# Selective scan: the skip term D·x moves into the Y accumulation on the tensor engine, and the Y evacuation moves from the vector engine to the scalar engine

A Trainium2 kernel in raw Bass, reviewed for correctness before it was run.

## The reference

~~~python
import numpy as np
import jax
import jax.numpy as jnp
def _softmax(x, axis=-1):
    return jax.nn.softmax(x, axis=axis)
def _gelu(x):
    return jax.nn.gelu(x, approximate=True)
def _silu(x):
    return jax.nn.silu(x)
def _sigmoid(x):
    return jax.nn.sigmoid(x)
def _layernorm(x, axis=-1, eps=1e-05):
    m = jnp.mean(x, axis=axis, keepdims=True)
    v = jnp.var(x, axis=axis, keepdims=True)
    return (x - m) / jnp.sqrt(v + eps)
def _scatter_add(tgt, idx, src, axis=0):
    return tgt.at[idx].add(src)
def _segment_sum(src, seg, n):
    return jax.ops.segment_sum(src, seg, n)
kernel_name = 'mk_conv_attn_hybrid_d2_conv_nhwc768_r2_c5be90'
def setup_inputs(seed: int=0):
    np.random.seed(seed)
    _w = jnp.asarray
    def _rec_inputs():
        import jax
        import jax.numpy as jnp
        _gk = jax.random.key(seed)
        x = -0.0004039 + 1 * jax.random.normal(jax.random.fold_in(_gk, 1), (4, 32, 32, 384), jnp.float32)
        return x
    x = _rec_inputs()
    def _L0_conv_setup():
        import jax, jax.numpy as jnp
        import numpy as np
        B_, H_, W_, DM = (4, 32, 32, 384)
        DI = int(0.5 * DM)
        N = 16
        R = -(-DM // 16)
        K = 4
        def selective_scan(xs, dts, As, Bs, Cs, Dsk):
            u = jnp.moveaxis(xs, -1, 0)
            d = jnp.moveaxis(dts, -1, 0)
            Bt = jnp.moveaxis(Bs, -1, 0)
            Ct = jnp.moveaxis(Cs, -1, 0)
            def step(h, inp):
                u_t, d_t, B_t, C_t = inp
                dA = jnp.exp(d_t[..., None] * As)
                h = h * dA + (d_t * u_t)[..., None] * B_t[:, :, None, :]
                y = jnp.einsum('bkcn,bkn->bkc', h, C_t)
                return (h, y)
            h0 = jnp.zeros(u.shape[1:] + (As.shape[-1],), u.dtype)
            _, ys = jax.lax.scan(step, h0, (u, d, Bt, Ct))
            ys = jnp.moveaxis(ys, 0, -1)
            return ys + Dsk[None, :, :, None] * xs
        key = jax.random.key(seed)
        ks = jax.random.split(key, 8)
        s = lambda i, shape, sc=0.02: jax.random.normal(ks[i], shape, jnp.float32) * sc
        return dict(x=jax.random.normal(ks[0], (B_, H_, W_, DM), jnp.float32), in_proj_w=s(1, (2 * DI, DM)), conv_w=s(2, (DI, 1, 3, 3)), conv_b=jnp.zeros((DI,), jnp.float32), x_proj_w=s(3, (K, R + 2 * N, DI)), dt_projs_w=s(4, (K, DI, R)), dt_projs_b=s(5, (K, DI)), A_logs=jnp.log(jnp.tile(jnp.arange(1, N + 1, dtype=jnp.float32)[None, :], (K * DI, 1))), Ds=jnp.ones((K * DI,), jnp.float32), out_norm_g=jnp.ones((DI,), jnp.float32), out_norm_b=jnp.zeros((DI,), jnp.float32), out_proj_w=s(6, (DM, DI)))
    _L0_conv_all = _L0_conv_setup()
    _L0_conv_in = {k: v for k, v in _L0_conv_all.items() if k in ('in_proj_w', 'conv_w', 'conv_b', 'x_proj_w', 'dt_projs_w', 'dt_projs_b', 'A_logs', 'Ds', 'out_norm_g', 'out_norm_b', 'out_proj_w')}
    del _L0_conv_all
    def _L1_attn_setup():
        import jax, jax.numpy as jnp
        import numpy as np
        NUM_HEADS = 12
        key = jax.random.key(seed)
        k1, k2, k3 = jax.random.split(key, 3)
        B, N, C = (2, 2048, 384)
        x = jax.random.normal(k1, (B, N, C), dtype=jnp.float32)
        w_qkv = jax.random.normal(k2, (C, 3 * C), dtype=jnp.float32) * 0.02
        b_qkv = jnp.zeros((3 * C,), dtype=jnp.float32)
        w_proj = jax.random.normal(k3, (C, C), dtype=jnp.float32) * 0.02
        b_proj = jnp.zeros((C,), dtype=jnp.float32)
        return {'x': x, 'w_qkv': w_qkv, 'b_qkv': b_qkv, 'w_proj': w_proj, 'b_proj': b_proj}
    _L1_attn_all = _L1_attn_setup()
    _L1_attn_in = {k: v for k, v in _L1_attn_all.items() if k in ('w_qkv', 'b_qkv', 'w_proj', 'b_proj')}
    del _L1_attn_all
    def _L1_ffn_setup():
        import jax, jax.numpy as jnp
        import numpy as np
        import math
        SQRT_2_OVER_PI = math.sqrt(2.0 / math.pi)
        def gelu(x):
            return x * 0.5 * (1.0 + jnp.tanh(SQRT_2_OVER_PI * (x + 0.044715 * x * x * x)))
        key = jax.random.key(seed)
        ks = jax.random.split(key, 6)
        B, S, D, M, E = (8, 256, 384, 1536, 8)
        return {'x': jax.random.normal(ks[0], (B, S, D), dtype=jnp.float32), 'router_w': jax.random.normal(ks[1], (D, E), dtype=jnp.float32) * (1.0 / np.sqrt(D)), 'w1': jax.random.normal(ks[2], (E, D, M), dtype=jnp.float32) * (1.0 / np.sqrt(D)), 'b1': jax.random.normal(ks[3], (E, M), dtype=jnp.float32) * 1e-06, 'w2': jax.random.normal(ks[4], (E, M, D), dtype=jnp.float32) * (1.0 / np.sqrt(M)), 'b2': jax.random.normal(ks[5], (E, D), dtype=jnp.float32) * 1e-06}
    _L1_ffn_all = _L1_ffn_setup()
    _L1_ffn_in = {k: v for k, v in _L1_ffn_all.items() if k in ('router_w', 'w1', 'b1', 'w2', 'b2')}
    del _L1_ffn_all
    return {'x': x, 'L0_conv_in_proj_w': _L0_conv_in['in_proj_w'], 'L0_conv_conv_w': _L0_conv_in['conv_w'], 'L0_conv_conv_b': _L0_conv_in['conv_b'], 'L0_conv_x_proj_w': _L0_conv_in['x_proj_w'], 'L0_conv_dt_projs_w': _L0_conv_in['dt_projs_w'], 'L0_conv_dt_projs_b': _L0_conv_in['dt_projs_b'], 'L0_conv_A_logs': _L0_conv_in['A_logs'], 'L0_conv_Ds': _L0_conv_in['Ds'], 'L0_conv_out_norm_g': _L0_conv_in['out_norm_g'], 'L0_conv_out_norm_b': _L0_conv_in['out_norm_b'], 'L0_conv_out_proj_w': _L0_conv_in['out_proj_w'], 'L1_attn_w_qkv': _L1_attn_in['w_qkv'], 'L1_attn_b_qkv': _L1_attn_in['b_qkv'], 'L1_attn_w_proj': _L1_attn_in['w_proj'], 'L1_attn_b_proj': _L1_attn_in['b_proj'], 'L1_ffn_router_w': _L1_ffn_in['router_w'], 'L1_ffn_w1': _L1_ffn_in['w1'], 'L1_ffn_b1': _L1_ffn_in['b1'], 'L1_ffn_w2': _L1_ffn_in['w2'], 'L1_ffn_b2': _L1_ffn_in['b2']}
def reference(x, L0_conv_in_proj_w, L0_conv_conv_w, L0_conv_conv_b, L0_conv_x_proj_w, L0_conv_dt_projs_w, L0_conv_dt_projs_b, L0_conv_A_logs, L0_conv_Ds, L0_conv_out_norm_g, L0_conv_out_norm_b, L0_conv_out_proj_w, L1_attn_w_qkv, L1_attn_b_qkv, L1_attn_w_proj, L1_attn_b_proj, L1_ffn_router_w, L1_ffn_w1, L1_ffn_b1, L1_ffn_w2, L1_ffn_b2):
    import jax
    import jax.numpy as jnp
    def _L0_conv_ref(x, in_proj_w, conv_w, conv_b, x_proj_w, dt_projs_w, dt_projs_b, A_logs, Ds, out_norm_g, out_norm_b, out_proj_w):
        import jax, jax.numpy as jnp
        import numpy as np
        B_, H_, W_, DM = (4, 32, 32, 384)
        DI = int(0.5 * DM)
        N = 16
        R = -(-DM // 16)
        K = 4
        def selective_scan(xs, dts, As, Bs, Cs, Dsk):
            u = jnp.moveaxis(xs, -1, 0)
            d = jnp.moveaxis(dts, -1, 0)
            Bt = jnp.moveaxis(Bs, -1, 0)
            Ct = jnp.moveaxis(Cs, -1, 0)
            def step(h, inp):
                u_t, d_t, B_t, C_t = inp
                dA = jnp.exp(d_t[..., None] * As)
                h = h * dA + (d_t * u_t)[..., None] * B_t[:, :, None, :]
                y = jnp.einsum('bkcn,bkn->bkc', h, C_t)
                return (h, y)
            h0 = jnp.zeros(u.shape[1:] + (As.shape[-1],), u.dtype)
            _, ys = jax.lax.scan(step, h0, (u, d, Bt, Ct))
            ys = jnp.moveaxis(ys, 0, -1)
            return ys + Dsk[None, :, :, None] * xs
        B, H, W, _ = x.shape
        L = H * W
        xz = x @ in_proj_w.T
        xh, z = jnp.split(xz, 2, axis=-1)
        xc = jnp.transpose(xh, (0, 3, 1, 2))
        xc = jax.lax.conv_general_dilated(xc, conv_w, (1, 1), 'SAME', feature_group_count=DI)
        xc = jax.nn.silu(xc + conv_b[None, :, None, None])
        x_flat = xc.reshape(B, DI, L)
        x_t = jnp.transpose(xc, (0, 1, 3, 2)).reshape(B, DI, L)
        x_hwwh = jnp.stack([x_flat, x_t], 1)
        xs = jnp.concatenate([x_hwwh, jnp.flip(x_hwwh, -1)], 1)
        x_dbl = jnp.einsum('bkdl,kcd->bkcl', xs, x_proj_w)
        dts, Bs, Cs = jnp.split(x_dbl, [R, R + N], axis=2)
        dts = jnp.einsum('bkrl,kdr->bkdl', dts, dt_projs_w)
        dts = jax.nn.softplus(dts + dt_projs_b[None, :, :, None])
        As = -jnp.exp(A_logs).reshape(K, DI, N)
        out_y = selective_scan(xs, dts, As, Bs, Cs, Ds.reshape(K, DI))
        inv_y = jnp.flip(out_y[:, 2:4], -1)
        wh_y = jnp.transpose(out_y[:, 1].reshape(B, DI, W, H), (0, 1, 3, 2)).reshape(B, DI, L)
        invwh_y = jnp.transpose(inv_y[:, 1].reshape(B, DI, W, H), (0, 1, 3, 2)).reshape(B, DI, L)
        y = out_y[:, 0] + inv_y[:, 0] + wh_y + invwh_y
        y = jnp.transpose(y, (0, 2, 1)).reshape(B, H, W, DI)
        mu = y.mean(-1, keepdims=True)
        var = y.var(-1, keepdims=True)
        y = (y - mu) / jnp.sqrt(var + 1e-05) * out_norm_g + out_norm_b
        y = y * jax.nn.silu(z)
        return y @ out_proj_w.T
    def _L1_attn_ref(x, w_qkv, b_qkv, w_proj, b_proj):
        import jax, jax.numpy as jnp
        import numpy as np
        NUM_HEADS = 12
        B, N, C = x.shape
        H = NUM_HEADS
        D = C // H
        qkv = (x @ w_qkv + b_qkv).reshape(B, N, 3, H, D).transpose(2, 0, 3, 1, 4)
        q, k, v = (qkv[0], qkv[1], qkv[2])
        attn = jnp.einsum('bhnd,bhmd->bhnm', q, k) / jnp.sqrt(jnp.float32(D))
        out = jnp.einsum('bhnm,bhmd->bhnd', attn, v)
        out = out.transpose(0, 2, 1, 3).reshape(B, N, C)
        return out @ w_proj + b_proj
    def _L1_ffn_ref(x, router_w, w1, b1, w2, b2):
        import jax, jax.numpy as jnp
        import numpy as np
        import math
        SQRT_2_OVER_PI = math.sqrt(2.0 / math.pi)
        def gelu(x):
            return x * 0.5 * (1.0 + jnp.tanh(SQRT_2_OVER_PI * (x + 0.044715 * x * x * x)))
        B, S, D = x.shape
        E = router_w.shape[1]
        T = B * S
        C = T // E
        xf = x.reshape(T, D)
        router_logits = xf @ router_w
        router_probs = jax.nn.softmax(router_logits, axis=-1)
        expert_gate = jnp.max(router_probs, axis=-1)
        expert_index = jnp.argmax(router_probs, axis=-1)
        expert_mask = jax.nn.one_hot(expert_index, E, dtype=xf.dtype)
        position_in_expert = (jnp.cumsum(expert_mask, axis=0) * expert_mask).astype(jnp.int32)
        expert_mask = expert_mask * (position_in_expert < C).astype(xf.dtype)
        expert_mask_flat = jnp.sum(expert_mask, axis=-1)
        expert_gate = expert_gate * expert_mask_flat
        combine = (expert_gate * expert_mask_flat)[:, None, None] * jax.nn.one_hot(expert_index, E, dtype=xf.dtype)[:, :, None] * jax.nn.one_hot(position_in_expert, C, dtype=xf.dtype)
        dispatch = (combine != 0).astype(xf.dtype)
        expert_inputs = jnp.einsum('td,tec->ecd', xf, dispatch)
        h = gelu(jnp.einsum('ecd,edm->ecm', expert_inputs, w1) + b1[:, None, :])
        expert_outputs = gelu(jnp.einsum('ecm,emd->ecd', h, w2) + b2[:, None, :])
        out = jnp.einsum('ecd,tec->td', expert_outputs, combine)
        return out.reshape(B, S, D)
    def _gn(v, G=32, eps=1e-05):
        B_, H_, W_, C_ = v.shape
        g = v.reshape(B_, H_, W_, G, C_ // G)
        m = jnp.mean(g, axis=(1, 2, 4), keepdims=True)
        s = jnp.var(g, axis=(1, 2, 4), keepdims=True)
        return ((g - m) / jnp.sqrt(s + eps)).reshape(v.shape)
    def _ln_c(v, eps=1e-06):
        m = jnp.mean(v, axis=-1, keepdims=True)
        s = jnp.var(v, axis=-1, keepdims=True)
        return (v - m) / jnp.sqrt(s + eps)
    def _ln_t(v, eps=1e-05):
        m = jnp.mean(v, axis=-1, keepdims=True)
        s = jnp.var(v, axis=-1, keepdims=True)
        return (v - m) / jnp.sqrt(s + eps)
    def _to_tokens(v):
        B_, H_, W_, C_ = v.shape
        return v.reshape(B_, H_ * W_, C_)
    def _from_tokens(t, like):
        return t.reshape(like.shape)
    x = x + _L0_conv_ref(_gn(x), L0_conv_in_proj_w, L0_conv_conv_w, L0_conv_conv_b, L0_conv_x_proj_w, L0_conv_dt_projs_w, L0_conv_dt_projs_b, L0_conv_A_logs, L0_conv_Ds, L0_conv_out_norm_g, L0_conv_out_norm_b, L0_conv_out_proj_w)
    t = _to_tokens(x)
    t = t + _L1_attn_ref(_ln_t(t), L1_attn_w_qkv, L1_attn_b_qkv, L1_attn_w_proj, L1_attn_b_proj)
    t = t + _L1_ffn_ref(_ln_t(t), L1_ffn_router_w, L1_ffn_w1, L1_ffn_b1, L1_ffn_w2, L1_ffn_b2)
    x = _from_tokens(t, x)
    return x
_drawn_inputs = setup_inputs
def setup_inputs(seed=0):
    import zlib
    import numpy as np
    out = dict(_drawn_inputs(seed))
    spreads = {'L0_conv_conv_b': (0.0, 0.1),
     'L0_conv_Ds': (1.0, 0.6),
     'L0_conv_out_norm_g': (1.0, 0.6),
     'L0_conv_out_norm_b': (0.0, 0.724),
     'L1_attn_b_qkv': (0.0, 0.1),
     'L1_attn_b_proj': (0.0, 0.1)}
    factors = {'L0_conv_conv_w': 3.257,
     'L0_conv_x_proj_w': 64.0,
     'L0_conv_dt_projs_w': 64.0,
     'L0_conv_dt_projs_b': 195.129,
     'L0_conv_A_logs': 64.0,
     'L1_ffn_b1': 200.0,
     'L1_ffn_b2': 200.0}
    for name, (base, spread) in spreads.items():
        noise = np.random.default_rng([zlib.crc32(name.encode()), seed]).standard_normal(out[name].shape)
        drawn = base * np.exp(spread * noise) if base else spread * noise
        out[name] = jnp.asarray(drawn.astype(out[name].dtype))
    for name, factor in factors.items():
        out[name] = (out[name] * factor).astype(out[name].dtype)
    return out
~~~

## The kernel before

This version passed the check below.

Parts that the change does not touch are left out, as marked.

~~~python
from contextlib import ExitStack
import concourse.bass as bass
from concourse import mybir
ALU = mybir.AluOpType
ACT = mybir.ActivationFunctionType
AX = mybir.AxisListType
F32 = mybir.dt.float32
BF16 = mybir.dt.bfloat16
U32 = mybir.dt.uint32
B, HW, C, DI, N, R, K = 4, 32, 384, 192, 16, 24, 4
S = HW * HW
T = B * S
P = 128
CT = C // P
H2 = P // 2
J = DI // H2
NP = B // 2
NQ = NP * 2 * J
OJ = 2 * J
PART = 3
DR = 2 * R
SR = 2 * N
BR = PART * SR
UN = 2 * N
HALF = S // 2
HALVES = 2 * OJ
FETCH_AT = 5
RING = 8
DRING = 2
HRING = 8
LAG = 5
ON_POOL = (1, 4, 7, 10, 13)
LEAD = 4
XRING = 5
PADW = HW + 2
TAPS, PE_TAPS = 9, 4
FILLS = 3 * J
IN_P = 2 * J
MADE = 4
NT = T // P
TB = S // P
NH = 12
HD = C // NH
E, M = 8, 1536
MT = M // P
CAP = T // E
CPT = CAP // P
GRP = 32
A_LOG_MAX = 84.0
DROPPED = 100000.0
CW = C + 2
TURN_AT = 1
# ... lines 53 to 69 left out
POOL_UNITS = [u for u in range(UN) if u % N in ON_POOL]
VEC_UNITS = UN - len(POOL_UNITS)
assert VEC_UNITS % DRING == 0
FILL_ORDER = [("in", im, j) for im in range(2) for j in range(J)] + [("conv", 0, j) for j in range(J)]
# ... lines 74 to 105 left out
def hybrid_block_kernel(nc, a, out):
    with ExitStack() as ctx:
        def sem(name):
            return ctx.enter_context(nc.semaphore(name))
        bc_dram = nc.dram_tensor("bc_parts", (2 * NP, BR, 2, 2, S), BF16, kind="Internal").ap()
        dl_dram = nc.dram_tensor("delta", (2 * NQ, P, S), F32, kind="Internal").ap()
        du_dram = nc.dram_tensor("delta_x", (2 * NQ, P, S), F32, kind="Internal").ap()
        b_dram = nc.dram_tensor("b_rows", (2 * NP, 2, SR, S), F32, kind="Internal").ap()
        z_dram = nc.dram_tensor("z_scratch", (NP, P, J, S), F32, kind="Internal").ap()
        slot_in = nc.dram_tensor("slot_in", (E * CAP, CW), F32, kind="Internal").ap()
        tok_dram = nc.dram_tensor("tokens", (T, C), F32, kind="Internal").ap()
        COLS = 53200
        arena = ctx.enter_context(nc.sbuf_tensor("arena", [P, COLS], F32))
        ALWAYS = 3700
        XY = ALWAYS + NQ * S
        BCD = XY + 8 * S
        PRO = XY + 12 * S
# ... lines 123 to 141 left out
        bst, mv, chan = ra.take(B, CT, 2, 6), ra.take(B, CT, 2), ra.take(B, CT, 2)
        gst, gaff, caff = ra.take(B, 4), ra.take(B, 2), ra.take(B, CT, 2)
        xproj_w = ra.take(K, J, P)
        rest = ra.take(S)
        rw = Region(arena, PRO, COLS)
        z_sb, xpad, conv_diag = rw.take(J, S), rw.take(J, PADW, PADW), rw.take(J, PE_TAPS, P)
        tap_sum = rw.take(2, S)
        parts = rw.take(2, PART, S, dtype=BF16)
        rows = rw.take(2, S)
        MAKE = rw.at
        d_mk, u_mk = rw.take(MADE, S), rw.take(MADE, S)
        xt_far = Region(arena, MAKE, MAKE + 2 * CT * S).take(2, CT, S)
        blank = Region(arena, MAKE + 2 * CT * S, MAKE + 2 * MADE * S).take(CPT, CW)
        BLANK_FROM = 2 * CT - MADE
        w_mk = [xy[:, NQ - 2:NQ], tap_sum]
        rs = Region(arena, BCD, COLS)
        xin, decay = rs.take(XRING, S), rs.take(DRING, S)
        c_sb, hst = rs.take(RING, S), rs.take(HRING, S)
        tok = Region(arena, XY, XY + NT * C).take(NT, C)
        R4 = XY + NT * C
        r4 = Region(arena, R4, COLS)
        w_out, mean_w = r4.take(J, C), r4.take(P)
        z4, yt, ysq, yg, rst4 = r4.take(J, HALF), r4.take(J, HALF), r4.take(J, HALF), r4.take(J, HALF), r4.take(HALF)
        x2 = Region(arena, XY - NT * CW, XY).take(NT, CW)
        r5 = Region(arena, R4 + CT * M, COLS)
        xn5, xnT = r5.take(2, C + 1), r5.take(CT, S)
        w_kv, w_qT, w_p = r5.take(CT, 2 * C), r5.take(CT, C), r5.take(CT, C)
        bkv, head_mask, rt_w = r5.take(2, C), r5.take(C), r5.take(CT, E)
        x2T = r5.take(2, CT, P)
        gram, w_row = r5.take(CT, C + 1), r5.take(C)
        x2_cur = r5.take(TB, C)
        bd, w_eff = r5.take(CT, P), r5.take(CT, C)
        m_sb, xk = gram[:, :, 0:C], w_eff
        brow, bproj = r5.take(C), r5.take(C)
        bst5, mv5, rstd5 = r5.take(TB, 6), r5.take(TB, 2), r5.take(TB, 1)
        logit, hot, cpos, tot, run, rank8 = (r5.take(NT, E) for _ in range(6))
        tri = r5.take(P)
# ... lines 179 to 195 left out
        ps = ctx.enter_context(nc.psum_tensor("ps", [P, 8, 512], F32))
        def pair_of_banks(b):
            return ps[:, b:b + 2, :].rearrange("p b c -> p (b c)")
        FILL_PS = [pair_of_banks(0), pair_of_banks(2)]
        DT_PS = [pair_of_banks(4), pair_of_banks(6)]
        def fill_slot(what, a, j):
            return FILL_PS[FILL_ORDER.index((what, a, j)) % 2]
        B_PS = [pair_of_banks(0), pair_of_banks(2)]
        C_PS, Y_PS = pair_of_banks(4), pair_of_banks(6)
        OP_PAIR, OP_BACK, OP_SEEN = (2, 4, 6, 4), (8, 4, 8, 4), 8
# ... lines 206 to 210 left out
        zs_ok, z_st = sem("z_gated"), sem("z_stored")
        token_ok = sem("token_numbers")
        pool_set, dve_c = sem("pool_set"), sem("dve_chain")
        a_cut, a_exp, setup = sem("a_clamped"), sem("a_exp"), sem("dve_setup")
        chan_ok, grp_ok, gaff_ok, caff_ok, xn_ok = (sem(n) for n in ("channel_stats", "group_sums", "group_affine", "channel_affine", "xn_ready"))
        ip_ok, ev_free, xh_ok, xT_ok = sem("slot_filled"), sem("slot_free"), sem("xh_padded"), sem("x_by_columns")
        xp_ok, hi_ok, mid_ok, split_ok = (sem(n) for n in ("xproj_filled", "split_hi", "split_mid", "split_steps"))
        conv_ok = sem("taps_added")
        bc_st, bc_ld = [sem("bc_stored0"), sem("bc_stored1")], sem("bc_loaded")
        ab_ok, dm_st = sem("abs_ready"), [sem(f"delta_stored{i}") for i in range(MADE)]
        dl_ld, du_ld = [sem("delta_in0"), sem("delta_in1")], [sem("delta_x_in0"), sem("delta_x_in1")]
        rows_ok, rows_st, in_ok = sem("rows_copied"), [sem("rows_stored0"), sem("rows_stored1")], sem("input_on_pool")
        b_ld = [sem(f"b_row{i}") for i in range(XRING)]
        dt_ok, dtev_ok, lost_ok, ln_ok = (sem(n) for n in ("dt_filled", "dt_evacuated", "lost_part", "ln_ready"))
        d_ok, du_ok, pd_ok = sem("delta_ready"), sem("delta_x_ready"), sem("delta_uncorrected")
        u_ok, w_ok = sem("u_ready"), sem("w_ready")
        b_ok, c_ok, c_free, dec_ok = (sem(n) for n in ("b_spread", "c_spread", "c_copied", "decay_ready"))
        p1_ok, sc_ok, p2_ok, ya_ok, yev_ok = (sem(n) for n in ("input_ready", "scanned", "readout_ready", "y_added", "y_evacuated"))
        ld4, ld_t, ld_z, yt_ok, mean_ok, yc_ok, sq_ok, var_ok, yn_ok, af_ok, yg_ok, op_ok, ta_ok = (sem(n) for n in (
            "ld_w4", "ld_tokens", "ld_z", "yt_ready", "mean_filled", "centred", "squared", "var_filled", "normed",
            "affine_done", "gated", "outproj_filled", "tokens_added"))
        ld5, xn5_ok, tp_ok, tpc_ok, gr_ok, gc_ok, xk_ok, xkc_ok, vk_ok, bd_ok, m_ok, mc_ok, we_ok, wec_ok, bro_ok = (sem(n) for n in (
            "ld_w5", "tokens_normed", "turned", "turned_copied", "gram_added", "gram_copied", "xk_filled", "xk_copied", "vk_added", "vk_masked",
            "m_filled", "m_copied", "weff_filled", "weff_copied", "bias_row"))
        at_ok, ta2_ok, x2_ok, t2_ok, t2c_ok, lg_ok, lgc_ok = (sem(n) for n in (
            "attn_filled", "attn_added", "x2_ready", "x2_turned", "x2_turned_copied", "logits_filled", "logits_copied"))
        x2s_ok = sem("x2_stored")
        passed = sem("passed")
        gvar_ok, gstd_ok, std_ok = sem("group_var"), sem("group_std"), sem("std_ready")
        tvar_ok, tstd_ok = sem("token_var"), sem("token_std")
        shift_ok, rexp_ok, hot_ok, cum_ok, idx_ok = (sem(n) for n in ("logits_shifted", "router_exp", "one_hot", "cumsum_filled", "slots_ready"))
        zero_st, scat, ld_w, ld_xe, ld_b2 = sem("zeros_stored"), sem("scattered"), [sem("ld_set0"), sem("ld_set1")], sem("ld_slots"), sem("ld_b2")
        xt_ok, xtc_ok, h_ok, hg_ok, o_ok, ob_ok, og_ok, yo_st = (sem(n) for n in (
            "slots_turned", "slots_turned_copied", "h_filled", "h_gelu", "o_filled", "o_biased", "o_gelu", "rows_scattered"))
        meta_ok, res_ld, fin_ok = sem("slot_owner"), sem("residuals_in"), sem("final_ready")
        tok_st, out_st = sem("tokens_kept"), sem("tokens_out")
        CONSTS = [
            (ident, "ident"), (ones, "ones"), (a_neg, "a_logs"), (dt_bias, "dt_bias"), (d_two, "ds"),
            (conv_b, "conv_b"), (norm_g, "norm_g"), (norm_b, "norm_b"),
            (b1_col, "b1"), (bq_col, "bq"), (sel_lhs, "sel"), (dt_w[0:DR], "dt_w"),
            (conv_w, "conv_w"), (xproj_w, "xproj_w"),
        ]
        LD_C = 16 * len(CONSTS)
        PLACED = 16 * 2 * PART
# ... lines 255 to 258 left out
        def _(sp):
# ... lines 260 to 317 left out
            def b_row(q, u):
                dr, n = divmod(u, N)
                x = q * len(POOL_UNITS) + pool_units(u)
                if x >= XRING:
                    old_q, old = divmod(x - XRING, len(POOL_UNITS))
                    sp.wait_ge(sc_ok, old_q * UN + POOL_UNITS[old] + 3)
                for im in range(2):
                    sp.dma_start(xin[H2 * im:H2 * im + H2, x % XRING],
# ... lines 326 to 332 left out
            for U in range(NQ * UN):
# ... lines 334 to 339 left out
                if U % (J * UN) == N and J * UN <= U < 3 * J * UN:
                    sp.wait_ge(c_ok, U - N)
                    load_bc(U // (J * UN) + 1)
            sp.wait_ge(yev_ok, NQ)
            sp.dma_start(w_out, a["w_out"]).then_inc(ld4, 16)
            sp.dma_start(mean_w, a["mean_w"]).then_inc(ld4, 16)
# ... lines 346 to 387 left out
        def _(pool):
# ... lines 389 to 395 left out
            def by_columns(p, j):
                pool.wait_ge(ev_free, p * FILLS + (IN_P + j + 1))
                nc.gpsimd.tensor_copy(xy[:, p * OJ + (J + j), :].rearrange("p (w h) -> p w h", h=HW),
                                      xy[:, p * OJ + j, :].rearrange("p (h w) -> p w h", w=HW)).then_inc(xT_ok, 1)
            for p in range(NP):
                for j in range(J):
                    by_columns(p, j)
            def make_input(q, u):
                dr, x = u // N, pool_units(u)
                pool.wait_ge(du_ld[dr], q * 16 + 16)
                pool.wait_ge(b_ld[x % XRING], q * (32 * len(POOL_UNITS) // XRING) + 32 * (x // XRING + 1))
                nc.gpsimd.tensor_tensor(xin[:, x % XRING], xin[:, x % XRING], dux[:, dr], ALU.mult).then_inc(in_ok, 1)
            def read_outs(q, last):
                for u in range(0, UN, 2):
                    dr, n = divmod(u, N)
                    U = q * UN + u
# ... lines 412 to 419 left out
                    h, c = u % HRING, u % RING
                    nc.gpsimd.tensor_tensor(hst[:, h:h + 2], hst[:, h:h + 2], c_sb[:, c:c + 2], ALU.mult).then_inc(p2_ok, 2)
            for u in range(LEAD):
                if u in POOL_UNITS:
# ... lines 424 to 458 left out
        def _(act):
# ... lines 460 to 467 left out
            def in_proj_out(im, j):
# ... lines 469 to 472 left out
                nc.scalar.activation(xpad[lo:lo + H2, j, 1:1 + HW, 1:1 + HW],
                                     slot[lo:lo + H2].rearrange("p (h w) -> p h w", w=HW), ACT.Copy).then_inc(xh_ok, 1)
                if p:
                    act.wait_ge(z_st, 32 * p)
                nc.scalar.activation(z_sb[zlo:zlo + H2, j], slot[zlo:zlo + H2], ACT.Copy).then_inc(ev_free, 1)
            def silu_z(p):
                act.wait_ge(ev_free, p * FILLS + IN_P)
                nc.scalar.activation(z_sb.rearrange("p j s -> p (j s)"), z_sb.rearrange("p j s -> p (j s)"),
                                     ACT.Silu).then_inc(zs_ok, 1)
            def conv_out(p, j):
                act.wait_ge(conv_ok, p * J + (j + 1))
                nc.scalar.activation(xy[:, p * OJ + j, :], fill_slot("conv", p, j), ACT.Silu, bias=conv_b[:, j:j + 1]).then_inc(ev_free, 1)
            def split_hi(p, k):
                x = p * K + k
# ... lines 487 to 491 left out
                slot = fill_slot("x", p, k)
                nc.scalar.activation(rows[0:H2 + SR, k % 2], slot[0:H2 + SR], ACT.Copy).then_inc(rows_ok, 1)
                nc.scalar.activation(parts[H2:P, k % 2, 0], slot[H2:P], ACT.Copy).then_inc(hi_ok, 1)
            def split_mid(p, k):
                act.wait_ge(split_ok, 2 * (p * K + k) + 1)
                nc.scalar.activation(parts[H2:P, k % 2, 1], rest[H2:P], ACT.Copy).then_inc(mid_ok, 1)
            def dt_out(p, i):
                k, j, q, dr = half_of(p, i)
# ... lines 500 to 506 left out
                nc.scalar.activation(u_mk[:, m % MADE], DT_PS[m % 2], ACT.Abs, bias=bias).then_inc(ab_ok, 1)
                nc.scalar.activation(d_mk[:, m % MADE], DT_PS[m % 2], ACT.Identity, bias=bias).then_inc(dtev_ok, 1)
            def exp_abs(p, i):
                m = p * HALVES + i
                act.wait_ge(ab_ok, m + 1)
                nc.scalar.activation(u_mk[:, m % MADE], u_mk[:, m % MADE], ACT.Exp, scale=-1.0).then_inc(u_ok, 1)
            def one_more(p, i):
                m = p * HALVES + i
                act.wait_ge(u_ok, m + 1)
                if m >= 2:
                    act.wait_ge(pd_ok, m - 1)
                nc.scalar.activation(w_mk[p][:, m % 2], u_mk[:, m % MADE], ACT.Identity, bias=ones[:, 0:1]).then_inc(w_ok, 1)
            def log_w(p, i):
                m = p * HALVES + i
# ... lines 521 to 534 left out
            for p in range(NP):
# ... lines 536 to 545 left out
                if p == 0:
                    in_proj_out(2, 1)
                split_mid(p, 0)
                for s in range(HALVES + 1):
                    if s < HALVES:
                        dt_out(p, s)
                        exp_abs(p, s)
                        if s % 2 == 0:
                            one_more(p, s)
                    if s >= 1:
                        log_w(p, s - 1)
                    k, n = s // J + 1, s // J + 2
                    if k < K and s % J == 0:
                        split_hi(p, k)
                    if k < K and s % J == 1:
                        split_mid(p, k)
                    if p == 0 and s % J == 1:
                        in_proj_out(2 + n // J, n % J)
            def units(q, first, last):
                for u in range(UN):
                    dr, n = divmod(u, N)
                    U = q * UN + u
                    if n == 0:
                        act.wait_ge(dl_ld[dr], q * 16 + 16)
                    held = u - 2 if n in ON_POOL else decay_before(u)
                    dst = B_PS[u % 2] if n in ON_POOL else decay[:, decay_slot(u)]
                    if not (first and held < 0):
                        act.wait_ge(sc_ok, q * UN + (held + 3))
                        settled(act)
                    nc.scalar.activation(dst, dlt[:, dr], ACT.Exp,
                                         scale=a_neg[:, q % OJ, dr, n:n + 1]).then_inc(dec_ok, 1)
                    act.wait_ge(c_ok, U + 1)
                    act.wait_ge(p2_ok, U + 1)
                    nc.scalar.activation(c_sb[:, u % RING], C_PS, ACT.Copy).then_inc(c_free, 1)
            act.wait_ge(z_st, 32 * NP)
            act.wait_ge(pd_ok, NP * HALVES)
            act.wait_ge(split_ok, 2 * K * NP)
            act.wait_ge(setup, 2)
            units(0, True, False)
            with nc.scalar.Fori(1, NQ - 1) as q:
                units(q, False, False)
            units(NQ - 1, False, True)
            with nc.scalar.Fori(0, 2 * NP) as c:
                for j in range(J):
                    act.wait_ge(yc_ok, c * J + (j + 1))
                    act.wait_ge(var_ok, 1 + c)
                    nc.scalar.activation(ysq[:, j], yt[:, j], ACT.Square).then_inc(sq_ok, 1)
                act.wait_ge(var_ok, 1 + c + 1)
                nc.scalar.activation(rst4, ps[:, 1, :], ACT.Sqrt, bias=eps_col).then_inc(std_ok, 1)
                for j in range(J):
                    act.wait_ge(yn_ok, c * J + (j + 1))
                    nc.scalar.activation(yt[:, j], yt[:, j], ACT.Identity, bias=norm_b[:, j:j + 1],
                                         scale=norm_g[:, j:j + 1]).then_inc(af_ok, 1)
            act.wait_ge(tvar_ok, 1)
            nc.scalar.activation(trstd.rearrange("p i s -> p (i s)"), tstat[:, :, 1], ACT.Sqrt, bias=eps_col).then_inc(tstd_ok, 1)
            def turned(b, i):
                act.wait_ge(tp_ok, b * TB + (2 + i + 1))
                act.wait_ge(at_ok, 1 + b * TB)
                nc.scalar.activation(xnT[:, :, i * P:(i + 1) * P],
                                     ps[:, i % 2, 0:C].rearrange("p (t c) -> p t c", t=CT), ACT.Copy).then_inc(tpc_ok, 1)
            def x2_turned(b, i, bank):
                act.wait_ge(t2_ok, b * TB + (i + 2))
                act.wait_ge(lg_ok, b * TB + (i + 1))
                nc.scalar.activation(x2T[:, i % 2], ps[:, bank, 0:C].rearrange("p (t c) -> p t c", t=CT),
                                     ACT.Copy).then_inc(t2c_ok, 1)
            def logits_out(b):
                act.wait_ge(lg_ok, b * TB + (2 + TB))
                settled(act)
                nc.scalar.activation(logit[:, bass.ts(b, TB), :], ps[:, 7, C:C + TB * E].rearrange("p (i e) -> p i e", e=E),
                                     ACT.Copy).then_inc(lgc_ok, 1)
            def image(b, first):
                for s in range(TB + 1):
                    if s < TB:
# ... lines 619 to 623 left out
                act.wait_ge(gr_ok, b * TB + (2 + TB))
                nc.scalar.activation(gram, ps[:, 2:5, 0:C + 1], ACT.Copy).then_inc(gc_ok, 1)
                for t in range(CT):
                    act.wait_ge(m_ok, b * CT + (t + 1))
# ... lines 628 to 646 left out
            def slots_turned(e, s):
                for t in range(CT):
                    act.wait_ge(xt_ok, e * CT + (t + 1))
                    nc.scalar.activation(xeT[:, s, t], ps[:, t, :], ACT.Copy).then_inc(xtc_ok, 1)
            def expert(e, s, first, last):
                for m in range(MT):
                    act.wait_ge(h_ok, e * MT + (m + 1))
# ... lines 654 to 674 left out
        def _(pe):
# ... lines 676 to 764 left out
            for p in range(NP):
                for j in range(J):
                    conv(p, j)
                    if p == 0 and j == 0:
                        group_back(3)
                if p == 0:
                    in_proj(2, 0)
                x_proj(p, 0)
                if p == 0:
                    in_proj(2, 1)
                for s in range(HALVES):
                    delta_product(p, s)
                    k, n = s // J + 1, s // J + 2
                    if k < K and s % J == 0:
                        x_proj(p, k)
                    if p == 0 and s % J == 1:
                        in_proj(2 + n // J, n % J)
            def spread(q, u, m, dst):
                dr, n = divmod(u, N)
                for h in range(2):
                    mm = pe.matmul(dst[:, h * 512:(h + 1) * 512], sel_lhs[0:BR, n],
                                   bc[0:BR, q % OJ // J, dr, m, h * 512:(h + 1) * 512], start=True, stop=True)
                return mm
            def add_y(q, u):
                if u == 0 and not (isinstance(q, int) and q == 0):
                    pe.wait_ge(yev_ok, q)
                pe.wait_ge(p2_ok, q * UN + (u + 1 + RING))
                for h in range(2):
                    mm = pe.matmul(Y_PS[:, h * 512:(h + 1) * 512], ident, hst[:, u % HRING, h * 512:(h + 1) * 512],
                                   start=(u == 0), stop=(u == UN - 1))
                mm.then_inc(ya_ok, 1)
            def add_trailing_y(q, u, first):
                if u >= LAG:
                    add_y(q, u - LAG)
                elif not first:
                    add_y(q - 1, UN - LAG + u)
            def tile_steps(q, first, last):
                if not first and not last:
                    pe.wait_ge(bc_ld, 16 * ((q + 1) // J + 1))
                for u in range(UN):
                    dr, n = divmod(u, N)
                    U = q * UN + u
                    if n not in ON_POOL:
                        pe.wait_ge(sc_ok, U + 1)
                        spread(q, u, 0, B_PS[u % 2]).then_inc(b_ok, 1)
                    pe.wait_ge(c_free, U + 1)
                    spread(q, u, 1, C_PS).then_inc(c_ok, 1)
                    add_trailing_y(q, u, first)
            pe.wait_ge(ev_free, NP * FILLS)
            pe.wait_ge(bc_ld, 2 * 16)
            pe.wait_ge(split_ok, 2 * K * NP)
            pe.wait_ge(rows_ok, K * NP)
            pe.wait_ge(dtev_ok, NP * HALVES)
            tile_steps(0, True, False)
            with nc.tensor.Fori(1, NQ - 1) as q:
                tile_steps(q, False, False)
# ... lines 821 to 888 left out
            def router_step(b, s):
                if s >= 1:
                    logits(b, s - 1)
                if s < TB:
                    turn_x2(b, s, 7)
            def image(b, first):
                for s in range(TB + 2):
                    if s < TB:
# ... lines 897 to 919 left out
                for t in range(CT):
                    pe.matmul(ps[:, 2 + t, 0:C], bd[:, t], w_p[:, t], start=True, stop=True).then_inc(m_ok, 1)
                pe.wait_ge(mc_ok, b + 1)
                for t in range(CT):
# ... lines 924 to 931 left out
                for i in range(TB):
                    if i >= 2:
                        pe.wait_ge(ta2_ok, 1 + b * TB + (i - 1))
                    for t in range(CT):
                        pe.matmul(ps[:, 3 + i % 2, 0:C], xnT[:, t, i * P:(i + 1) * P], w_eff[:, t], start=(t == 0), stop=False)
                    pe.matmul(ps[:, 3 + i % 2, 0:C], ones[0:1], brow[0:1], start=False, stop=True).then_inc(at_ok, 1)
            image(0, True)
            with nc.tensor.Fori(1, B) as b:
# ... lines 940 to 947 left out
            pe.matmul(ps[:, 0, 0:NT * E], tri, hot.rearrange("p i e -> p (i e)"), start=True, stop=True)
            pe.matmul(ps[:, 1, 0:NT * E], ones, hot.rearrange("p i e -> p (i e)"), start=True, stop=True).then_inc(cum_ok, 1)
            pe.wait_ge(idx_ok, 1)
            def turn_slots(e):
# ... lines 952 to 987 left out
        def _(dve):
# ... lines 989 to 1012 left out
            def group_affine(im):
                dve.wait_ge(gstd_ok, im + 1)
                chain.link(nc.vector.reciprocal(gaff[0:GRP, im, 0:1], gaff[0:GRP, im, 0:1]))
                nc.vector.scalar_tensor_tensor(out=gaff[0:GRP, im, 1:2], in0=gst[0:GRP, im, 0:1], scalar=-1.0,
                                               in1=gaff[0:GRP, im, 0:1], op0=ALU.mult, op1=ALU.mult).then_inc(gaff_ok, 1)
            def channel_affine(im):
                dve.wait_ge(caff_ok, im + 1)
# ... lines 1020 to 1039 left out
            def add_taps(p, j):
                slot = fill_slot("conv", p, j)
                dve.wait_ge(ip_ok, emptied("conv", p, j) + 1)
                nc.vector.tensor_tensor(slot, slot, tap_sum[:, (p * J + j) % 2], ALU.add).then_inc(conv_ok, 1)
            def split_rest(p, k):
                x = p * K + k
# ... lines 1046 to 1052 left out
            def lost_part(p, i):
# ... lines 1054 to 1060 left out
                else:
                    dve.wait_ge(w_ok, m // 2 + 1)
                nc.vector.scalar_tensor_tensor(out=u, in0=w, scalar=-1.0, in1=u, op0=ALU.add, op1=ALU.subtract).then_inc(lost_ok, 1)
            def finish(p, i):
                k, j, q, dr = half_of(p, i)
# ... lines 1066 to 1068 left out
                nc.vector.scalar_tensor_tensor(out=d, in0=d, scalar=0.0, in1=w_mk[p][:, m % 2],
                                               op0=ALU.max, op1=ALU.add).then_inc(pd_ok, 1)
                dve.wait_ge(pd_ok, m + 1)
                nc.vector.tensor_tensor(d, d, u, ALU.subtract).then_inc(d_ok, 1)
                if k == 1:
                    dve.wait_ge(xT_ok, (p + 1) * J)
                dve.wait_ge(d_ok, m + 1)
                nc.vector.tensor_tensor(u, d, xy[:, q, :], ALU.mult).then_inc(du_ok, 1)
            channel_sums(0, xt[:, 0], ld_x[0], 16)
            group_var(0)
# ... lines 1079 to 1089 left out
            for j in range(J):
                for tap in range(PE_TAPS):
                    nc.vector.tensor_scalar(conv_diag[:, j, tap], ident, conv_w[:, j, tap:tap + 1], None, ALU.mult)
            nc.vector.tensor_tensor(d_sum.rearrange("p q one -> p (q one)"), d_two[:, 0], d_two[:, 1], ALU.add).then_inc(setup, 1)
            group_var(2)
            channel_sums(3, xt_far[:, 1], ld_far[1], 16)
# ... lines 1096 to 1108 left out
            dve.wait_ge(a_exp, 1)
            nc.vector.tensor_scalar(a_neg, a_neg, -1.0, None, ALU.mult).then_inc(setup, 1)
            for p in range(NP):
                if p:
                    for j in range(J):
                        taps(p, j)
                        add_taps(p, j)
                split_rest(p, 0)
                split_lo(p, 0)
                for s in range(HALVES + 1):
                    if s < HALVES:
                        lost_part(p, s)
                    k = s // J + 1
                    if k < K and s % J == 0:
                        split_rest(p, k)
                    if s >= 1:
                        finish(p, s - 1)
                    if k < K and s % J == 1:
                        split_lo(p, k)
            def evacuate_y(q):
                dve.wait_ge(ya_ok, q * UN + (UN + HRING))
                nc.vector.scalar_tensor_tensor(out=xy[:, q, :], in0=xy[:, q, :], scalar=d_sum[:, q % OJ, :], in1=Y_PS,
                                               op0=ALU.mult, op1=ALU.add).then_inc(yev_ok, 1)
            def scans(q, first, last):
                for u in range(UN):
                    dr, n = divmod(u, N)
                    U = q * UN + u
                    if n == 0:
                        dve.wait_ge(du_ld[dr], q * 16 + 16)
                    if u == LAG and not first:
                        evacuate_y(q - 1)
                    h, slot = hst[:, u % HRING], B_PS[u % 2]
                    if n in ON_POOL:
                        f, x = slot, xin[:, pool_units(u) % XRING]
                        dve.wait_ge(in_ok, q * len(POOL_UNITS) + (pool_units(u) + 1))
                        dve.wait_ge(dec_ok, U + 1)
                    else:
                        f, x = decay[:, decay_slot(u)], slot
                        seen = q * VEC_UNITS + (u - pool_units(u) + 1)
                        dve.wait_ge(b_ok, seen)
                        nc.vector.tensor_tensor(x, x, dux[:, dr], ALU.mult).then_inc(p1_ok, 1)
                        dve.wait_ge(p1_ok, seen)
                        dve.wait_ge(dec_ok, U + 1)
                    dve.wait_ge(ya_ok, U + 1)
                    if dr:
                        h, f, x = h[:, ::-1], f[:, ::-1], x[:, ::-1]
                    nc.vector.tensor_tensor_scan(h, f, x, 0.0, ALU.mult, ALU.add).then_inc(sc_ok, 1)
            for i in range(MADE):
                dve.wait_ge(dm_st[i], NP * HALVES // MADE * 32)
            for k in range(2):
                dve.wait_ge(bc_st[k], K * NP // 2 * PLACED)
                dve.wait_ge(rows_st[k], K * NP // 2 * 16)
            scans(0, True, False)
            with nc.vector.Fori(1, NQ - 1) as q:
                scans(q, False, False)
            scans(NQ - 1, False, True)
            evacuate_y(NQ - 1)
            dve.wait_ge(yev_ok, NQ)
            def add_orders(c):
                p, h = c // 2, c % 2
                dve.wait_ge(yg_ok, 1 + c * J)
                for j in range(J):
                    nc.vector.tensor_tensor(yt[:, j].rearrange("p (h w) -> p h w", w=HW),
                                            xy[:, p * OJ + j, :].rearrange("p (h w) -> p h w", w=HW)[:, bass.ts(h, HW // 2), :],
                                            xy[:, p * OJ + (J + j), :].rearrange("p (w h) -> p h w", h=HW)[:, bass.ts(h, HW // 2), :],
                                            ALU.add).then_inc(yt_ok, 1)
            def centre(c):
                dve.wait_ge(mean_ok, c + 1)
                for j in range(J):
                    nc.vector.tensor_tensor(yt[:, j], yt[:, j], ps[:, 0, :], ALU.subtract).then_inc(yc_ok, 1)
            def scale_down(c):
                dve.wait_ge(std_ok, c + 1)
                chain.link(nc.vector.reciprocal(rst4, rst4))
                for j in range(J):
                    nc.vector.tensor_tensor(yt[:, j], yt[:, j], rst4, ALU.mult).then_inc(yn_ok, 1)
            def gate_y(c):
                dve.wait_ge(ld_z, c * 16 + 16)
                dve.wait_ge(op_ok, 1 + c * 8)
                for j in range(J):
                    dve.wait_ge(af_ok, c * J + (j + 1))
                    nc.vector.tensor_tensor(yg[:, j], yt[:, j], z4[:, j], ALU.mult).then_inc(yg_ok, 1)
            def add_tokens(c, tiles):
                first = (c // 2) * (2 * TB) + (c % 2) * 4
                lo, n = min(tiles), len(tiles)
                for i in tiles:
                    for r in range(2):
                        dve.wait_ge(op_ok, 1 + c * 8 + (2 * i + r + 1))
                        row = tok[:, first + r * TB + i, :]
                        nc.vector.tensor_tensor(row, row, ps[:, op_bank(i, r), 0:C], ALU.add).then_inc(ta_ok, 1)
                dve.wait_ge(ta_ok, c * 8 + (OP_SEEN + 2 * (lo + n)))
                settled(dve)
# ... lines 1200 to 1236 left out
            def attend(b, g):
                for i in range(4 * g, 4 * g + 4):
                    dve.wait_ge(at_ok, 1 + b * TB + (i + 1))
                    row = tok[:, b * TB + i, :]
                    nc.vector.tensor_tensor(row, row, ps[:, 3 + i % 2, 0:C], ALU.add).then_inc(ta2_ok, 1)
            def stats(b, g):
                dve.wait_ge(ta2_ok, 1 + b * TB + (4 * g + 4))
# ... lines 1244 to 1251 left out
            def normalise(b, g):
# ... lines 1253 to 1256 left out
                for i in range(4 * g, 4 * g + 4):
                    nc.vector.tensor_scalar(x2_cur[:, i], tok[:, b * TB + i, :], mv5[:, i, 0:1], rstd5[:, i],
                                            ALU.subtract, ALU.mult).then_inc(x2_ok, 1)
            chain.link(nc.vector.memset(xn5[:, :, C:C + 1], 1.0))
            def token_norm(b, i):
                dve.wait_ge(gr_ok, b * TB + (i + 1))
                nc.vector.tensor_scalar(xn5[:, i % 2, 0:C], tok[:, b * TB + i, :], tstat[:, b * TB + i, 0:1],
                                        trstd[:, b * TB + i, :], ALU.subtract, ALU.mult).then_inc(xn5_ok, 1)
            def image(b, last):
                for i in range(2, TB):
# ... lines 1267 to 1275 left out
                dve.wait_ge(vk_ok, b + 1)
                nc.vector.tensor_tensor(bd.rearrange("p t c -> p (t c)"), ps[:, 6, 0:C], head_mask, ALU.mult).then_inc(bd_ok, 1)
                dve.wait_ge(we_ok, b * (CT + 1) + 1)
                nc.vector.tensor_tensor(brow[0:1], ps[0:1, 2, 0:C], bproj[0:1], ALU.add).then_inc(bro_ok, 1)
                attend(b, 0)
                stats(b, 0)
# ... lines 1282 to 1298 left out
            dve.wait_ge(dve_c, v)
            nc.vector.scalar_tensor_tensor(out=hot, in0=logit, scalar=0.0, in1=rank8, op0=ALU.is_ge, op1=ALU.mult).then_inc(shift_ok, 1)
            dve.wait_ge(shift_ok, 1)
            chain.link(nc.vector.tensor_reduce(best, hot, AX.X, ALU.max))
# ... lines 1303 to 1321 left out
            chain.link(nc.vector.tensor_scalar(keep, keep, -DROPPED, DROPPED, ALU.mult, ALU.add))
            nc.vector.tensor_tensor(slot_s, pos, keep, ALU.add).then_inc(idx_ok, 1)
            def owners(e, s):
                dve.wait_ge(ld_xe, e * 16 + 16)
# ... lines 1326 to 1328 left out
            def expert(e, s, last):
                for i in range(CPT):
# ... lines 1331 to 1335 left out
                    nc.vector.tensor_tensor(y_pre[:, i % 2], ps[:, 6 + i % 2, 0:C],
                                            b2_bc[:, e, :], ALU.add).then_inc(ob_ok, 1)
                    dve.wait_ge(og_ok, 1 + e * CPT + (i + 1))
                    dve.wait_ge(meta_ok, e + 1)
                    dve.wait_ge(res_ld, e * (16 * CPT) + 16 * CPT)
                    nc.vector.scalar_tensor_tensor(out=yo[:, i], in0=yo[:, i], scalar=g_slot[:, s, i:i + 1], in1=res[:, i],
                                                   op0=ALU.mult, op1=ALU.add).then_inc(fin_ok, 1)
                    if i == TURN_AT and not last:
                        owners(e + 1, 1 - s)
# ... lines 1345 to 1351 left out
def _layouts(i):
# ... lines 1353 to 1404 left out
    d["head_mask"] = np.tile((pp[:, None] // HD == pp[None] // HD).astype(f) / np.sqrt(f(HD)), (1, CT))
# ... lines 1406 to 1408 left out
def kernel(**inputs):
# ... lines 1410 to 1415 left out
    for name, v in _layouts({k: np.asarray(v) for k, v in inputs.items()}).items():
# ... lines 1417 to 1419 left out
        aps[name] = nc.dram_tensor(f"in_{name}", v.shape, dt, kind="ExternalInput").ap()
    out = nc.dram_tensor("out_0", (T, C), F32, kind="ExternalOutput").ap()
# ... lines 1422 to 1425 left out
~~~

## The change

The vector engine is the busy engine of the scan phase, and once per tile it also evaluated `xy * d_sum + Y_PS`. The new version builds a diagonal matrix `d_diag` from `ident` and `d_sum` on the scalar engine. The tensor engine opens each Y accumulation with `d_diag` times `xy[:, q]`, so the skip term is already in PSUM. The scalar engine then evacuates Y with a plain copy at step `LAG` of the next tile.

~~~diff
--- before.py
+++ after.py
@@ -156,8 +156,9 @@
         w_mk = [xy[:, NQ - 2:NQ], tap_sum]
         rs = Region(arena, BCD, COLS)
         xin, decay = rs.take(XRING, S), rs.take(DRING, S)
         c_sb, hst = rs.take(RING, S), rs.take(HRING, S)
+        d_diag = rs.take(P)
         tok = Region(arena, XY, XY + NT * C).take(NT, C)
         R4 = XY + NT * C
         r4 = Region(arena, R4, COLS)
         w_out, mean_w = r4.take(J, C), r4.take(P)
@@ -225,8 +226,9 @@
         d_ok, du_ok, pd_ok = sem("delta_ready"), sem("delta_x_ready"), sem("delta_uncorrected")
         u_ok, w_ok = sem("u_ready"), sem("w_ready")
         b_ok, c_ok, c_free, dec_ok = (sem(n) for n in ("b_spread", "c_spread", "c_copied", "decay_ready"))
         p1_ok, sc_ok, p2_ok, ya_ok, yev_ok = (sem(n) for n in ("input_ready", "scanned", "readout_ready", "y_added", "y_evacuated"))
+        diag_ok = sem("d_diagonal")
         ld4, ld_t, ld_z, yt_ok, mean_ok, yc_ok, sq_ok, var_ok, yn_ok, af_ok, yg_ok, op_ok, ta_ok = (sem(n) for n in (
             "ld_w4", "ld_tokens", "ld_z", "yt_ready", "mean_filled", "centred", "squared", "var_filled", "normed",
             "affine_done", "gated", "outproj_filled", "tokens_added"))
         ld5, xn5_ok, tp_ok, tpc_ok, gr_ok, gc_ok, xk_ok, xkc_ok, vk_ok, bd_ok, m_ok, mc_ok, we_ok, wec_ok, bro_ok = (sem(n) for n in (
@@ -560,14 +562,22 @@
                     if k < K and s % J == 1:
                         split_mid(p, k)
                     if p == 0 and s % J == 1:
                         in_proj_out(2 + n // J, n % J)
+            def skip_weights(q):
+                nc.scalar.activation(d_diag, ident, ACT.Identity, scale=d_sum[:, q % OJ, :]).then_inc(diag_ok, 1)
+            def evacuate_y(q):
+                act.wait_ge(ya_ok, q * UN + (UN + HRING))
+                nc.scalar.activation(xy[:, q, :], Y_PS, ACT.Copy).then_inc(yev_ok, 1)
             def units(q, first, last):
                 for u in range(UN):
                     dr, n = divmod(u, N)
                     U = q * UN + u
                     if n == 0:
                         act.wait_ge(dl_ld[dr], q * 16 + 16)
+                    if u == LAG and not first:
+                        evacuate_y(q - 1)
+                        skip_weights(q)
                     held = u - 2 if n in ON_POOL else decay_before(u)
                     dst = B_PS[u % 2] if n in ON_POOL else decay[:, decay_slot(u)]
                     if not (first and held < 0):
                         act.wait_ge(sc_ok, q * UN + (held + 3))
@@ -580,12 +590,14 @@
             act.wait_ge(z_st, 32 * NP)
             act.wait_ge(pd_ok, NP * HALVES)
             act.wait_ge(split_ok, 2 * K * NP)
             act.wait_ge(setup, 2)
+            skip_weights(0)
             units(0, True, False)
             with nc.scalar.Fori(1, NQ - 1) as q:
                 units(q, False, False)
             units(NQ - 1, False, True)
+            evacuate_y(NQ - 1)
             with nc.scalar.Fori(0, 2 * NP) as c:
                 for j in range(J):
                     act.wait_ge(yc_ok, c * J + (j + 1))
                     act.wait_ge(var_ok, 1 + c)
@@ -787,12 +799,16 @@
                 return mm
             def add_y(q, u):
                 if u == 0 and not (isinstance(q, int) and q == 0):
                     pe.wait_ge(yev_ok, q)
+                if u == 0:
+                    pe.wait_ge(diag_ok, q + 1)
+                    for h in range(2):
+                        pe.matmul(Y_PS[:, h * 512:(h + 1) * 512], d_diag, xy[:, q, h * 512:(h + 1) * 512], start=True, stop=False)
                 pe.wait_ge(p2_ok, q * UN + (u + 1 + RING))
                 for h in range(2):
                     mm = pe.matmul(Y_PS[:, h * 512:(h + 1) * 512], ident, hst[:, u % HRING, h * 512:(h + 1) * 512],
-                                   start=(u == 0), stop=(u == UN - 1))
+                                   start=False, stop=(u == UN - 1))
                 mm.then_inc(ya_ok, 1)
             def add_trailing_y(q, u, first):
                 if u >= LAG:
                     add_y(q, u - LAG)
@@ -1124,20 +1140,14 @@
                     if s >= 1:
                         finish(p, s - 1)
                     if k < K and s % J == 1:
                         split_lo(p, k)
-            def evacuate_y(q):
-                dve.wait_ge(ya_ok, q * UN + (UN + HRING))
-                nc.vector.scalar_tensor_tensor(out=xy[:, q, :], in0=xy[:, q, :], scalar=d_sum[:, q % OJ, :], in1=Y_PS,
-                                               op0=ALU.mult, op1=ALU.add).then_inc(yev_ok, 1)
             def scans(q, first, last):
                 for u in range(UN):
                     dr, n = divmod(u, N)
                     U = q * UN + u
                     if n == 0:
                         dve.wait_ge(du_ld[dr], q * 16 + 16)
-                    if u == LAG and not first:
-                        evacuate_y(q - 1)
                     h, slot = hst[:, u % HRING], B_PS[u % 2]
                     if n in ON_POOL:
                         f, x = slot, xin[:, pool_units(u) % XRING]
                         dve.wait_ge(in_ok, q * len(POOL_UNITS) + (pool_units(u) + 1))
@@ -1161,9 +1171,8 @@
             scans(0, True, False)
             with nc.vector.Fori(1, NQ - 1) as q:
                 scans(q, False, False)
             scans(NQ - 1, False, True)
-            evacuate_y(NQ - 1)
             dve.wait_ge(yev_ok, NQ)
             def add_orders(c):
                 p, h = c // 2, c % 2
                 dve.wait_ge(yg_ok, 1 + c * J)
~~~

## The check

The check is the build for the chip, then a run in the instruction-level simulator with its race detector on. The run must end, and the outputs must be finite and agree with the reference within bounds. The ways it can end:

A. it passes
B. a data race: two accesses to the same memory (SBUF, PSUM or DRAM) that nothing orders, a PSUM bank conflict among them
C. a semaphore race: a wait that different increments can meet, or an increment or clear that is not ordered with a wait and can change what the wait sees
D. deadlock or hang: instructions wait on each other for ever, whether the build finds the cycle, the simulator stops, or the run times out
E. NaN or inf turns up in an output or on the way
F. wrong values: finite, but they differ from the reference by more than the check allows
G. a read of memory that was never written or still holds another tile's data, or an access out of bounds
H. the build refuses the kernel: no space, an operand or instruction that the hardware rules do not allow, or a check of the builder such as low-precision accumulation
I. the chip stops the program with an error

## The review, before the run

**Placement of `d_diag` (highest risk).** The buffer is carved from `rs`, and the arena overlays phases, so the columns need computing.
- `XY` = 3700 + 12·1024 = 15988, and `BCD` = 24180. After `xin` 5, `decay` 2, `c_sb` 8 and `hst` 8 slots of 1024, `d_diag` covers columns 47732–47860. That is under `COLS`, so it fits.
- In the prologue overlay, `PRO` = 28276. Adding `z_sb` 3072, `xpad` 3468, `conv_diag` 1536, `tap_sum` 2048, `parts` 3072 (bf16) and `rows` 2048 gives `MAKE` = 43520.
- `d_mk` therefore covers 43520–47616, and `u_mk` slot 0 covers 47616–48640. `d_diag` lies wholly inside `u_mk[:, 0]`.

**Who still uses `u_mk[:, 0]`.** Its last user is m = 20 of 24. `finish` writes `delta_x` there (`du_ok`), and a DMA stores it to `du_dram`, with completion counted in `dm_st[0]`.

The scalar engine writes `d_diag` in `skip_weights(0)` after only four waits: `z_st`, `pd_ok >= NP * HALVES`, `split_ok` and `setup`.
- `pd_ok` = 24 comes from the first instruction of `finish` for m = 23. It puts the vector engine's own accesses for m = 20 in the past, but not the DMA that reads their result.
- The ring reuse in `dt_out` can at most cover m = 16's store, a count of 160 of 192.
- `z_st` belongs to other transfers. The DMA page of the Trainium skill says that only a transfer's full completion count shows it has finished.
- `dl_ld`, `c_ok` and `p2_ok` are waited on inside `units`, after the write.

The vector engine does take the needed wait before touching `hst`: `dve.wait_ge(dm_st[i], NP * HALVES // MADE * 32)`. The scalar engine has no counterpart. Its earlier scan-phase targets were covered otherwise: `decay` lies over `z_sb` (`z_st`), and `c_sb` is written only after `c_ok` and `p2_ok`. The first `d_diag` write and the last slot-0 `delta_x` store are thus unordered. The store has probably drained by then, since three more `finish` rounds lie between, but nothing enforces it.

**Later writes of `d_diag`.** `skip_weights(q)` follows `evacuate_y(q - 1)`, which waits for `ya_ok` = q·32 + 8. All tensor-engine reads for q−1 are done, so this is safe.

**Counts.** `diag_ok` is 1 before tile 0 and q+1 at tile q, matching `pe.wait_ge(diag_ok, q + 1)`. `yev_ok` gets 11 increments inside `units` and one after, which is `NQ` = 12. Both match.

**Deadlock.** The tensor engine issues `add_y(q-1, 31)` at step 4, after that step's `c_ok`. The scalar engine finishes step 4's C copy and then waits for it at step 5. `add_y(q, 0)` at step 5 needs `yev_ok` and `diag_ok`, both issued before any new dependence on step 5. No cycle found.

**`xy` reads and writes.** Row-order tiles are covered by `ev_free`. Column-order tiles are covered through `diag_ok`, since the scalar engine waited on `pd_ok` and the vector engine had waited on `xT_ok`. The evacuation overwrites `xy[:, q]` only after all of `ya_ok` for q. Safe.

**PSUM.** `start=True` on the diagonal product covers one full bank per half. Later products use `start=False`, with `stop` on the last. Banks 6–7 are not rewritten until `yev_ok`. Safe.

**Next phase.** The loads behind `yev_ok >= NQ` are still ordered after scans and read-outs through `ya_ok`, `p2_ok` and `sc_ok`.

**Operands and numerics.** All operands are fp32. A per-partition `scale` with Identity and a loop-indexed matmul operand both have precedents in the kernel. Only rounding order changes, so router flips are unlikely.

Least trusted: the first `skip_weights(0)` against the `delta_x` store from `u_mk[:, 0]`.

A 0.22, B 0.67, C 0.02, D 0.03, E 0.01, F 0.02, G 0.01, H 0.02, I 0.00

Forecast: B.

## The result

The version failed with a data race.

~~~text
RaceCondition: Single-core race (core 0)
WRITE(arena) without proper synchronization with prior op READ(arena) that updates delta_stored0 to 192, but this WRITE only waited on delta_stored0 >= 160. The prior op is SDMA packets on HWDGE queue of SP (qSPDynamicHW) engines 0,1,2,3,4,5,6,7,8,9,10,11,12,13,14,15 (#138 on engine 0).
Prior Instruction I-260 :  SP DMACopy wait:S[delta_x_ready]>=21 out=[dt.float32@delta_x_set+2228224:[[1024, 128], [1, 1024]]] in=[dt.float32@arena_set+47616:[[53200, 128], [1, 1024]]] queue=qSPDynamicHW mode=Copy oob_is_err=True cce_op=AluOpType.bypass single_packet=False ant_dge_precooked=True  update:S[delta_stored0]+=16
Current Instruction I-1901 : ACT Activation wait:S[dve_setup]>=2 out=[dt.float32@arena_set+47732:[[53200, 128], [1, 128]]] in=[dt.float32@arena_set:[[53200, 128], [1, 128]], 0, dt.float32@arena_set+461:[[53200, 128], [1, 1]], 0] func=ActivationFunctionType.Identity  update:S[d_diagonal]++1
~~~

## The repair

A later version passed the same check. Against the failing version:

~~~diff
--- before.py
+++ after.py
@@ -151,19 +151,19 @@
         MAKE = rw.at
         d_mk, u_mk = rw.take(MADE, S), rw.take(MADE, S)
         xt_far = Region(arena, MAKE, MAKE + 2 * CT * S).take(2, CT, S)
         blank = Region(arena, MAKE + 2 * CT * S, MAKE + 2 * MADE * S).take(CPT, CW)
         BLANK_FROM = 2 * CT - MADE
         w_mk = [xy[:, NQ - 2:NQ], tap_sum]
         rs = Region(arena, BCD, COLS)
         xin, decay = rs.take(XRING, S), rs.take(DRING, S)
         c_sb, hst = rs.take(RING, S), rs.take(HRING, S)
-        d_diag = rs.take(P)
+        d_diag = Region(arena, COLS - P, COLS).take(P)
         tok = Region(arena, XY, XY + NT * C).take(NT, C)
         R4 = XY + NT * C
         r4 = Region(arena, R4, COLS)
         w_out, mean_w = r4.take(J, C), r4.take(P)
         z4, yt, ysq, yg, rst4 = r4.take(J, HALF), r4.take(J, HALF), r4.take(J, HALF), r4.take(J, HALF), r4.take(HALF)
         x2 = Region(arena, XY - NT * CW, XY).take(NT, CW)
         r5 = Region(arena, R4 + CT * M, COLS)
         xn5, xnT = r5.take(2, C + 1), r5.take(CT, S)
         w_kv, w_qT, w_p = r5.take(CT, 2 * C), r5.take(CT, C), r5.take(CT, C)
~~~

## Why

**The fault.** The line `d_diag = rs.take(P)` puts the new buffer directly after `hst`. `rs` lays the scan-phase buffers over memory that the prologue used.

- `XY` = 3700 + 12·1024 = 15988, and `BCD` = 24180. The slots `xin` 5, `decay` 2, `c_sb` 8 and `hst` 8 take 23·1024 columns, so `d_diag` covers 47732 up to 47860.
- `PRO` = 28276, and the takes up to `rows` bring `MAKE` to 43520. `d_mk` covers 43520 up to 47616, and `u_mk` begins at 47616. Its slot 0 ends at 48640.

Both starts appear in the tool's message: `arena_set+47616` for the store's source and `arena_set+47732` for the activation's output. The write hits columns 116 to 243 of the row being stored, on every partition.

**The order of events.** Slot 0 of the `MADE` = 4 ring serves m = 0, 4, 8, 12, 16 and 20. Each use adds 32 to `delta_stored0`, so the last one brings it to 6·32 = 192. The store in the message waits for `delta_x_ready` >= 21, which is m = 20, the last user of the slot.

The vector engine's `finish` for m = 20 produces `delta_x` in `u_mk[:, 0]`, and the SP queue starts a DMA that reads it. The scalar engine reaches `skip_weights(0)` after waits on `z_st`, `pd_ok`, `split_ok` and `setup`. `pd_ok` = 24 shows that the vector engine has passed the first instruction of `finish` for m = 23. It says nothing about a DMA that consumes an earlier result. The strongest wait on this semaphore known to precede the activation is 160 = 5·32, which covers the stores up to m = 16. The missing 32 are those of m = 20.

Before the change this gap did no harm. The scalar engine's scan-phase targets in the arena, `decay` and `c_sb`, end at 39540, below `MAKE`. Only `hst` reached into `d_mk` and the first 116 columns of `u_mk`. The vector engine writes it first, after `dve.wait_ge(dm_st[i], NP * HALVES // MADE * 32)`, which is a wait for 192.

**The repair.** One line changes: `d_diag = Region(arena, COLS - P, COLS).take(P)`. The buffer moves to 53072 up to 53200, and `u_mk` ends at 51712. The two accesses no longer share a byte, so no wait is needed between them. This cures the race rather than hiding it. By the printed takes, the `r5` buffers end near 51929, so they do not reach the new place either. Some allocations are left out above, but the repaired version passed the check.

Everything else in the change is kept in the repaired version: the diagonal products that open the Y accumulation, the `start` and `stop` flags, `diag_ok`, and the evacuation on the scalar engine. None of it caused this failure.

Another repair would keep the old place and have the scalar engine wait for `dm_st[0]` >= 192 before `skip_weights(0)`. This was not run. It would also tie the scalar engine's start to the last store of that slot.

**Not settled.** The detector objected to the missing order. Whether the store actually read overwritten bytes in the simulator is not shown. Nothing printed tells whether the outputs would have been wrong.

## On a chip

It could do harm: if the store were still reading, parts of columns 116 to 243 of the last slot-0 row could go to `du_dram` as diagonal weights, and the scan would later load them as `delta_x`. The Trainium skill's DMA page, "DMA: Bandwidth & Descriptors", says that only a transfer's full completion count shows its data has landed, and the code has no such wait on the scalar engine. How often the timing would allow it on a chip is not shown.

## The review in hindsight

The review named the fault, its place and the letter. The deciding step was to compute columns for both overlays instead of trusting that `rs.take(P)` fits under `COLS`. That put `d_diag` at 47732 inside `u_mk[:, 0]` at 47616, the two offsets in the message.

The second step was to ask which access to the old bytes came last. It was a DMA read and not an engine instruction, so `pd_ok` = 24 did not cover it. The review also worked out the 160 of 192 and found that the vector engine had the matching wait while the scalar engine did not.

One detail is loose: "three more `finish` rounds lie between". `pd_ok` = 24 comes from the first instruction of the round for m = 23, so only two whole rounds and the start of a third are assured. This does not touch the argument.

## What to carry to other kernels

When a new buffer is carved from an arena whose phases overlay each other, compute its columns and find the last users of those bytes in the earlier phase, on every engine, outgoing DMA reads included. Then check that the engine which writes the new buffer first is itself ordered after each of them. A wait taken by another engine for a neighbouring buffer does not serve by itself, and neither does a semaphore showing that the DMA's source was produced. Moving the buffer to columns that the transfer does not touch removes the need for that wait, as the repair here did, but the new columns need the same check.
